# Attention, gated experts, LSTM, feed-forward and capacity-routed experts over 2048 tokens

A Trainium2 kernel in raw Bass, and a series of changes to it. Each change is traced through the code, then its result is given.

The kernel keeps 2048 tokens in SBUF as 16 tiles of 128 rows in `X` and gives each engine its own instruction stream in one block. Sync loads weights and context tiles, and the Tensor engine runs 16 units of a first attention, an eight-expert layer on split operands, 32 units of two further attentions, an LSTM over 64 steps, a feed-forward layer and eight routed experts. The Vector engine does the normalisation, softmax and routing arithmetic, the Scalar engine evacuates PSUM and applies activation functions, and GpSimd prepares constants, adds residuals and issues the indirect DMAs. Buffers are mostly pairs chosen by unit parity. All order between engines comes from named semaphores with counted waits: DMAs add 16 each and compute instructions add 1.

## The inputs

The reference program's inputs, by name, type and shape:

~~~text
x: float32 [32, 64, 128]
ctx_1024: float32 [32, 64, 128]
mask_Bx1x1xS2_ff0: float32 [32, 1, 1, 64]
L0_xattn_w_q: float32 [128, 128]
L0_xattn_b_q: float32 [128]
L0_xattn_w_k: float32 [128, 128]
L0_xattn_b_k: float32 [128]
L0_xattn_w_v: float32 [128, 128]
L0_xattn_b_v: float32 [128]
L0_xattn_w_o: float32 [128, 128]
L0_xattn_b_o: float32 [128]
L0_ffn_shared_gate: float32 [128, 352]
L0_ffn_shared_up: float32 [128, 352]
L0_ffn_shared_down: float32 [352, 128]
L0_ffn_routed_gate: float32 [7, 128, 352]
L0_ffn_routed_up: float32 [7, 128, 352]
L0_ffn_routed_down: float32 [7, 352, 128]
L0_ffn_Wr: float32 [128, 7]
L0_ffn_routing_bias: float32 [7]
L1_xattn_tgt_bias: float32 [1, 1, 64, 64]
L1_xattn_src_wq: float32 [128, 128]
L1_xattn_src_bq: float32 [128]
L1_xattn_src_wk: float32 [128, 128]
L1_xattn_src_bk: float32 [128]
L1_xattn_src_wv: float32 [128, 128]
L1_xattn_src_bv: float32 [128]
L1_xattn_src_wo: float32 [128, 128]
L1_xattn_src_bo: float32 [128]
L1_xattn_tgt_wq: float32 [128, 128]
L1_xattn_tgt_bq: float32 [128]
L1_xattn_tgt_wk: float32 [128, 128]
L1_xattn_tgt_bk: float32 [128]
L1_xattn_tgt_wv: float32 [128, 128]
L1_xattn_tgt_bv: float32 [128]
L1_xattn_tgt_wo: float32 [128, 128]
L1_xattn_tgt_bo: float32 [128]
L1_xattn_lstm_w: float32 [384, 512]
L1_xattn_lstm_b: float32 [512]
L1_xattn_ffn_w1: float32 [128, 512]
L1_xattn_ffn_b1: float32 [512]
L1_xattn_ffn_w2: float32 [512, 128]
L1_xattn_ffn_b2: float32 [128]
L1_ffn_wg: float32 [128, 8]
L1_ffn_w1: float32 [8, 128, 512]
L1_ffn_b1: float32 [8, 512]
L1_ffn_w2: float32 [8, 512, 128]
L1_ffn_b2: float32 [8, 128]
~~~

## The kernel

This version passes the check below. Parts that the changes do not touch are left out, as marked.

~~~python
from contextlib import ExitStack
import concourse.bass as bass
import numpy as np
from concourse import mybir
F32 = mybir.dt.float32
U32 = mybir.dt.uint32
I32 = mybir.dt.int32
F32R = mybir.dt.float32r
ALU = mybir.AluOpType
ACT = mybir.ActivationFunctionType
AX = mybir.AxisListType
P = 128
D = 128
B, S = 32, 64
T = B * S
NT = T // P
H, DK = 16, 8
RG = 4
HR = H // RG
NC = H // 2
E0, HID = 8, 352
NR = E0 - 1
CH = [(0, 128), (128, 128), (256, 96)]
QUAD = 4
NCH = E0 * HID // P
CHUNKS = [(4 * f + e, c) for f in range(E0 // QUAD) for e in range(QUAD) for c in range(3 if e < QUAD - 1 else 2)]
LAST = {e: max(a for a, (x, _) in enumerate(CHUNKS) if x == e) for e in range(E0)}
E1, DFF = 8, 512
NF = DFF // P
CAP = int(1.25 * T / E1)
SL = [(0, 128), (128, 128), (256, 64)]
NSLOT = E1 * CAP
DR = D + 2
NOWHERE = 65536.0
QSCALE = float(DK) ** -0.5
EPS = 1e-5
GRP = T // 512
BURST = 20
WARM_LSTM = 1
BLK = 4
NBLK = S // BLK
NU0, NU1 = NT, 2 * NT
ROUTE_STEPS = 12
GROUPS = [(0, 4), (4, 8), (8, 11), (11, NT)]
ADDED_AT = [4 * hi + 7 for _, hi in GROUPS[:3]]
C_BQ, C_BK, C_BV = [0, 3, 6], [1, 4, 7], [2, 5, 8]
C_BO1, C_BO2 = 9, 10
C_LB, C_F1, C_B1 = 11, 15, 19
N_COLS = C_B1 + E1 * NF
def wait(eng, sem, value):
    if isinstance(value, int) and value <= 0:
        return
    eng.wait_ge(sem, value)
# ... lines 54 to 62 left out
def steps4(eng, n, step):
    for j in range(4):
        step(j, j)
    with eng.Fori(1, n // 4 - 1) as g:
        for j in range(4):
            step(4 * g + j, j)
    for j in range(4):
        step(n - 4 + j, j)
def steps_of_tiles(eng, step):
    def four(g):
        for j in range(4):
            step(4 * g + j, j, 2 * g + j // 2)
# ... lines 75 to 78 left out
def known(v, *values):
    return isinstance(v, int) and v in values
def build(nc, io, out):
    with ExitStack() as ctx:
        def sb(name, shape, dt=F32):
            return ctx.enter_context(nc.sbuf_tensor(name, shape, dt))
        def psum(name, shape):
            return ctx.enter_context(nc.psum_tensor(name, shape, F32))
        def sem(name):
            return ctx.enter_context(nc.semaphore(name))
        slots_in = nc.dram_tensor("slots_in", (NSLOT, DR), F32, kind="Internal").ap()
        x_mid = nc.dram_tensor("x_mid", (T, D), F32, kind="Internal").ap()
        X = sb("X", [P, NT, D])
# ... lines 92 to 97 left out
        XN = big[:, 4096:4096 + NT * DR].rearrange("p (i d) -> p i d", i=NT)
        G = [big[:, i * 512:i * 512 + 512].rearrange("p (t g b) -> p t g b", t=BLK, g=4) for i in range(2)]
# ... lines 100 to 123 left out
        xo = [sb(f"xo{i}", [P, D]) for i in range(2)]
        wat = sb("wat", [P, 12, D])
        wg = sb("wg", [P, E0, HID])
        wu = sb("wu", [P, E0, HID])
# ... lines 128 to 133 left out
        cols = sb("cols", [P, N_COLS])
        rows = sb("rows", [P, 2, D])
        rb = sb("rb", [P, NR])
        msk = sb("msk", [P, NT, S])
# ... lines 138 to 162 left out
        with ExitStack() as parts_only:
            def part(name, n):
                return parts_only.enter_context(nc.sbuf_tensor(name, [P, n], F32R))
            xP = [part(f"xP{i}", T) for i in range(2)]
            wgP = [part(f"wgP{i}", E0 * HID) for i in range(2)]
            wuP = [part(f"wuP{i}", E0 * HID) for i in range(2)]
        b2r = sb("b2r", [P, E1, D])
        Hall = sb("Hall", [P, S, B])
        earlier = sb("earlier", [P, P])
        xsT = [sb(f"xsT{i}", [P, CAP]) for i in range(2)]
        w1s = sb("w1s", [P, E1, DFF])
        w2s = sb("w2s", [P, E1, NF, D])
        hE = [sb(f"hE{i}", [P, NF, CAP]) for i in range(2)]
        lwo = hE[0][:, :, :].rearrange("p c t -> p (c t)")[:, 0:8 * P].rearrange("p (m g) -> p m g", m=2)
        l_bias = sb("l_bias", [P, 4])
        yo = [sb(f"yo{i}", [P, 3, D]) for i in range(2)]
        SC = psum("SC", [P, RG, 512])
        PJ = psum("PJ", [P, 512])
        PT = psum("PT", [P, 2, 512])
        MI = psum("MI", [P, 512])
        TPB = [MI, PJ]
        names = """x_loaded x_rest_loaded first_loaded consts_loaded attn_w_rest expert_w_loaded attn_w_loaded moe0_w_loaded late_w_loaded b2r_loaded zero_ready zero_stored
            prep_done prep_step
            ln_stats ln_newton ln_xn ln_transposed ln_evacuated logits_done logits_copied
            x0_split x_split w_rounded w_split
            proj_done q_ready kexp_ready scores_done biased_done max_done soft_done exp_done
            pt_done pt_copied pv_done recip_done norm_done ot_done ot_copied wo_done xo_ready resid_done
            v_copied fold_done fold_copied l_bias_ready kv_copied g_done g_copied xtm_copied bo_added b2_added x_mid_stored x_mid_loaded
            route_step sig_ready route_done
            gu_done silu_done h_done down_done acc_done
            gates_done o_gate_done tanh_done o_done ab_done c_done tc_done h_ready
            f_done relu_done f2_done f_added rows_transposed rows_evacuated last_evacuated rows_logits rows_copied token_kept
            gate_step gexp_ready onehot_ready count_done slots_ready scattered
            xin_transposed xin_copied e1_done e1_relu_a e1_relu_v e2_done y_biased y_ready
            out_stored""".split()
        s = {n: sem(n) for n in names}
        kv_loaded = [sem(f"kv_loaded{i}") for i in range(2)]
        xin_loaded = [sem(f"xin_loaded{i}") for i in range(E1)]
        y_added = [sem(f"y_added{i}") for i in range(2)]
        N_FIRST, N_CONST, N_MOE, N_LATE = 3, 7, 5, 8
        block = ctx.enter_context(nc.Block())
        @block.sync
        def _(sp):
            x_tiles = io["x"].rearrange("(i p) d -> p i d", p=P)
            sp.dma_start(X[:, 0:4, :], x_tiles[:, 0:4, :]).then_inc(s["x_loaded"], 16)
            for dst, src in ((ident, "ident"), (cols, "cols"), (hm, "hm")):
                sp.dma_start(dst[:, :], io[src]).then_inc(s["first_loaded"], 16)
            sp.dma_start(wat[:, 0:4, :], io["wat"][:, 0:4, :]).then_inc(s["attn_w_loaded"], 16)
            def ctx_tile(i, p):
                sp.dma_start(kvs[p][:, :], io["ctxT"][:, bass.ds(i * P, P)]).then_inc(kv_loaded[p], 16)
            def load0(n, p):
                wait(sp, s["proj_done"], n - 1)
                ctx_tile(n, p)
            load0(0, 0)
            sp.dma_start(X[:, 4:NT, :], x_tiles[:, 4:NT, :]).then_inc(s["x_rest_loaded"], 16)
            load0(1, 1)
            for dst, src in ((rows, "rows"), (small, "small"), (rb, "rb"), (sooner, "sooner"), (wr, "wr"), (wg1, "wg1"),
                             (token, "token")):
                sp.dma_start(dst[:].rearrange("p a b -> p (a b)") if len(dst.shape) == 3 else dst[:, :],
                             io[src]).then_inc(s["consts_loaded"], 16)
            sp.dma_start(wat[:, 4:12, :], io["wat"][:, 4:12, :]).then_inc(s["attn_w_rest"], 16)
            sp.dma_start(wg[:, :, :], io["wg"]).then_inc(s["moe0_w_loaded"], 16)
            sp.dma_start(wu[:, :, :], io["wu"]).then_inc(s["moe0_w_loaded"], 16)
            for c in range(2):
                sp.dma_start(wd[:, :, c, :], io["wd"][:, c * P:c * P + P, :].rearrange("e p d -> p e d")
                             ).then_inc(s["moe0_w_loaded"], 16)
            sp.dma_start(wd[0:96, :, 2, :], io["wd"][:, 256:352, :].rearrange("e p d -> p e d")
                         ).then_inc(s["moe0_w_loaded"], 16)
            with sp.Fori(1, NU0 // 2) as g:
                load0(2 * g, 0)
                load0(2 * g + 1, 1)
            for dst, src in ((lw[:, :, :], io["lw"]), (f1[:, :], io["f1"]),
                             (f2[:, :, :], io["f2"].rearrange("(c p) d -> p c d", p=P)),
                             (msk[0:64, :, :], io["msk"][0]), (msk[64:128, :, :], io["msk"][1]),
                             (tb[0:64, :], io["tb"]), (tb[64:128, :], io["tb"]), (same_b[:, :], io["same_b"])):
                sp.dma_start(dst, src).then_inc(s["late_w_loaded"], 16)
            sp.wait_ge(s["zero_ready"], 1)
            sp.dma_start(slots_in.rearrange("(p r) d -> p (r d)", p=P), zeros).then_inc(s["zero_stored"], 16)
            def ctx_again(i):
                wait(sp, s["proj_done"], NU0 + 2 * i - 1)
                ctx_tile(i, 0)
            def expert_weights(e):
                sp.dma_start(w1s[:, bass.ds(e, 1), :].rearrange("p a f -> p (a f)"),
                             io["e1w1"][bass.ds(e * P, P), :]).then_inc(s["expert_w_loaded"], 16)
                sp.dma_start(w2s[:, bass.ds(e, 1), :, :].rearrange("p a c d -> p (a c) d"),
                             io["e1w2"][bass.ds(e * DFF, DFF), :].rearrange("(c p) d -> p c d", p=P)
                             ).then_inc(s["expert_w_loaded"], 16)
            ctx_again(0)
            sp.wait_ge(s["gu_done"], GRP * NCH)
            for dst, src in ((b2r[:, :, :], "b2r"), (earlier[:, :], "earlier")):
                sp.dma_start(dst, io[src]).then_inc(s["b2r_loaded"], 16)
            sp.wait_ge(s["acc_done"], GRP * E0 + 2)
            sp.dma_start(x_mid.rearrange("(i p) d -> p i d", p=P), X[:, :, :]).then_inc(s["x_mid_stored"], 16)
# ... lines 256 to 277 left out
            for u in range(2):
                sp.wait_ge(y_added[u], 48 * E1 // 2)
        @block.gpsimd
        def _(pool):
            k = [0]
            def link(ins):
                k[0] += 1
                ins.then_inc(s["prep_step"], 1)
                pool.wait_ge(s["prep_step"], k[0])
            pool.memset(zeros, 0.0).then_inc(s["zero_ready"], 1)
            for u in range(4):
                link(pool.memset(vblk[u][:, :, :, :, :], 0.0))
            for u in range(4):
                for h in range(2):
                    link(pool.memset(vblk[u][64 * h:64 * h + 64, :, :, h, DK:DK + 1], 1.0))
            link(pool.memset(warm[:, :], 0.0))
            link(pool.memset(c2[1][:, :], 0.0))
            pool.memset(h_zero[:, :], 0.0).then_inc(s["h_ready"], 1)
            pool.wait_ge(s["first_loaded"], 16 * N_FIRST)
            def scaled(ap, factor):
                link(pool.tensor_scalar(ap, ap, factor, None, ALU.mult))
            for a in range(3):
                scaled(cols[:, C_BQ[a]:C_BQ[a] + 1], QSCALE)
            link(pool.tensor_tensor(cols[:, C_BO1:C_BO1 + 1], cols[:, C_BO1:C_BO1 + 1], cols[:, C_BO2:C_BO2 + 1],
                                    ALU.add))
            scaled(cols[:, C_LB:C_LB + 1], 0.5)
            scaled(cols[:, C_LB + 2:C_LB + 4], 0.5)
            pool.sem_inc(s["prep_done"], 1)
            pool.wait_ge(s["ln_xn"], GRP)
            pool.wait_ge(s["consts_loaded"], 16 * N_CONST)
            for q in range(GRP):
                x4 = X[:, 4 * q:4 * q + 4, :]
                pool.tensor_tensor(x4, x4, rows[:, 0:1, :].broadcast_to([P, 4, D]), ALU.add).then_inc(s["bo_added"], 1)
            pool.wait_ge(s["bo_added"], GRP)
            pool.wait_ge(s["moe0_w_loaded"], 16 * N_MOE)
            def resid(n, p):
                pool.wait_ge(s["xo_ready"], n + 1)
                xt = X[:, bass.ds(n, 1), :].rearrange("p a d -> p (a d)")
                pool.tensor_tensor(xt, xo[p][:, :], xt, ALU.add).then_inc(s["resid_done"], 1)
            def resid2(e, _):
                for u, (w, parts) in enumerate(((wg, wgP), (wu, wuP))):
                    resid(2 * e + u, u)
                    src, hi, lo = w[:, bass.ds(e, 1), :].rearrange("p a k -> p (a k)"), *(
                        part[:, bass.ds(e * HID, HID)] for part in parts)
                    pool.tensor_copy(hi, src).then_inc(s["w_rounded"], 1)
                    pool.wait_ge(s["w_rounded"], 2 * e + u + 1)
                    pool.tensor_tensor(lo, src, hi, ALU.subtract).then_inc(s["w_split"], 1)
            pool.sem_inc(s["resid_done"], 2)
            steps(pool, NU0 // 2, resid2)
            for q in range(1, GRP):
                pool.wait_ge(s["ln_evacuated"], GRP + q + 1)
                pool.tensor_tensor(*(a[:, q * 512:q * 512 + 512] for a in (xP[1], xnT, xP[0])), ALU.subtract
                                   ).then_inc(s["x_split"], 1)
            pool.wait_ge(s["late_w_loaded"], 16 * N_LATE)
            scaled(lw[:, :, 0:P], 0.5)
            scaled(lw[:, :, 2 * P:4 * P], 0.5)
# ... lines 334 to 337 left out
            def kv_copy(i):
                pool.wait_ge(s["proj_done"], NU0 + 2 * i)
                pool.tensor_copy(kvs[1][:, :], xnT[:, bass.ds(i * P, P)]).then_inc(s["kv_copied"], 1)
            def tile(i, more):
                if more:
                    kv_copy(i + 1)
                pool.tensor_copy(xtm.rearrange("p (t b) -> p b t", b=B)[:, bass.ds(2 * i, 2), :],
                                 xnT[:, bass.ds(i * P, P)].rearrange("p (b t) -> p b t", b=2)).then_inc(s["xtm_copied"], 1)
            kv_copy(0)
            pool.wait_ge(s["ln_evacuated"], 3 * GRP)
# ... lines 348 to 352 left out
            pool.wait_ge(s["slots_ready"], 1)
            pool.wait_ge(s["zero_stored"], 16)
            pool.wait_ge(s["token_kept"], 1)
            for i in range(NT):
                pool.indirect_dma_start(slots_in, bass.IndirectOffsetOnAxis(ap=slot[:, i:i + 1], axis=0),
                                        XN[:, i, :], None, bounds_check=NSLOT - 1, oob_is_err=False
                                        ).then_inc(s["scattered"], 16)
            pool.wait_ge(s["out_stored"], 64)
            for e in range(E1):
                p = e % 2
                pool.wait_ge(s["y_ready"], e + 1)
                for c, (_, w) in enumerate(SL):
                    pool.indirect_dma_start(out, bass.IndirectOffsetOnAxis(ap=home[0:w, e, c:c + 1], axis=0),
                                            yo[p][0:w, c, :], None, bounds_check=T - 1, oob_is_err=False,
                                            compute_op=ALU.add).then_inc(y_added[p], 16)
        @block.tensor
        def _(pe):
            pe.wait_ge(s["first_loaded"], 16 * N_FIRST)
            def rows_turned(m, bank):
                pe.wait_ge(s["ln_xn"], m + 1)
                for t in range(4):
                    last = pe.transpose(bank[:, t * P:t * P + P], xn[m % 2][:, t, :], ident[:, :])
                last.then_inc(s["ln_transposed"], 1)
            def route_logits(g):
                pe.wait_ge(s["ln_evacuated"], GRP + g + 1)
                for t in range(4):
                    o, i = 32 * g + 8 * t, 4 * g + t
                    last = pe.matmul(PJ[:, o:o + 8], xnT[:, i * P:i * P + P], wr[:, :], start=True, stop=True)
                last.then_inc(s["logits_done"], 1)
            def proj(a, n, i, p):
# ... lines 383 to 392 left out
                wait(pe, s["kexp_ready"], n)
                xt = xnT[:, bass.ds(i * P, P)]
                pe.matmul(PJ[:, 0:P], wat[:, 4 * a, :], xt, start=True, stop=True)
                pe.matmul(PJ[:, P:2 * P], wat[:, 4 * a + 1, :], kvs[p][:, :], start=True, stop=True)
                pe.matmul(PJ[:, 2 * P:3 * P], kvs[p][:, :], wat[:, 4 * a + 2, :], start=True, stop=True
                          ).then_inc(s["proj_done"], 1)
            def keep_warm(bank, n):
                for _ in range(n):
                    pe.matmul(bank, warm[:, 0:P], warm[:, :], start=True, stop=True)
# ... lines 402 to 418 left out
            def pv(n, p, v):
                pe.wait_ge(s["v_copied"], n + 1)
                for c in range(NC):
                    if c % 4 == 0:
                        pe.wait_ge(s["pt_copied"], 2 * n + 1 + c // 4)
                    for b in range(2):
                        last = pe.matmul(MI[S * b:S * b + S, 18 * c:18 * c + 18], PTs[p][:, c, S * b:S * b + S],
                                         vblk[v][:, c, b, :, :], start=True, stop=True)
                last.then_inc(s["pv_done"], 1)
            def out_t(n, p):
                pe.wait_ge(s["norm_done"], n + 1)
                pe.transpose(MI[:, 0:P], on[p][:, :, :], ident[:, :]).then_inc(s["ot_done"], 1)
            rows_turned(0, MI)
            pe.wait_ge(s["attn_w_loaded"], 16)
            pe.wait_ge(s["prep_done"], 1)
            pe.wait_ge(s["ln_evacuated"], 1)
            def out0(n, p):
                pe.wait_ge(s["ot_copied"], n + 1)
                wait(pe, s["xo_ready"], n)
                pe.matmul(MI[:, P:2 * P], oT[p][:, :], wat[:, 3, :], start=True, stop=True).then_inc(s["wo_done"], 1)
            def step0(n, v):
                p = v % 2
# ... lines 441 to 457 left out
                        pe.wait_ge(s["ln_evacuated"], GRP)
                    wait(pe, s["ot_copied"], n - 1)
                    wait(pe, s["xo_ready"], n - 2)
                    pv(n - 1, 1 - p, (v - 1) % 4)
            proj(0, 0, 0, 0)
            scores(0, 0, "soft_done", 0)
            proj(0, 1, 1, 1)
            rows_turned(1, MI)
            proj(0, 2, 2, 0)
            steps4(pe, NU0, step0)
            probs_t(NU0 - 1, 1)
            pe.wait_ge(s["norm_done"], NU0 - 1)
            out0(NU0 - 3, 1)
            out_t(NU0 - 2, 0)
            pe.wait_ge(s["ot_copied"], NU0 - 1)
            pe.wait_ge(s["xo_ready"], NU0 - 2)
            pv(NU0 - 1, 1, (NU0 - 1) % 4)
            pe.wait_ge(s["kexp_ready"], NU0)
            pe.wait_ge(s["consts_loaded"], 16 * N_CONST)
            rows_turned(GRP, PJ)
            pe.wait_ge(s["norm_done"], NU0)
            out0(NU0 - 2, 0)
            out_t(NU0 - 1, 1)
            route_logits(0)
            out0(NU0 - 1, 1)
            pe.wait_ge(s["moe0_w_loaded"], 16 * N_MOE)
            pe.wait_ge(s["x0_split"], 1)
            for q in range(GRP):
                wait(pe, s["x_split"], q)
                xq = [part[:, q * 512:q * 512 + 512] for part in xP]
                def product(bank, parts, o):
                    pairs = ((0, 0), (0, 1), (1, 0))
                    for j, (a, b) in enumerate(pairs):
                        last = pe.matmul(bank, parts[a][:, o:o + P], xq[b], start=(j == 0), stop=(j == 2))
                    return last
                def down(e):
                    pe.wait_ge(s["h_done"], q * NCH + LAST[e] + 1)
                    pe.wait_ge(s["acc_done"], q * E0 + e + 1)
                    for t in range(4):
                        for c, (_, w) in enumerate(CH):
                            h = hD[e // QUAD] if e % QUAD == QUAD - 1 and c == 2 else hT[e % 2][:, c, :]
                            last = pe.matmul(PT[:, e % 2, t * P:t * P + P], h[0:w, t * P:t * P + P],
                                             wd[0:w, e, c, :], start=(c == 0), stop=(c == 2))
                    last.then_inc(s["down_done"], 1)
# ... lines 502 to 512 left out
                        rows_turned(GRP + 1, MI)
                    elif q == 0 and a == 18:
                        pe.wait_ge(s["ln_evacuated"], GRP + 2)
                        rows_turned(GRP + 2, MI)
                    elif q == 0 and a == 20:
                        pe.wait_ge(s["logits_copied"], 1)
                        route_logits(1)
                    elif q == 0 and a == 21:
                        pe.wait_ge(s["ln_evacuated"], GRP + 3)
                        rows_turned(GRP + 3, MI)
                    elif q == 1 and a == 0:
                        route_logits(2)
                        route_logits(3)
                    elif q and a == 16:
                        pe.wait_ge(s["ln_evacuated"], 2 * GRP + q - 1)
                        rows_turned(2 * GRP + q - 1, MI)
                down(E0 - 1)
            pe.wait_ge(s["prep_done"], 2)
            pe.wait_ge(s["attn_w_rest"], 16)
            pe.wait_ge(s["h_done"], GRP * NCH)
            for u in range(2):
                pe.matmul(SC[:, u, :], wat[:, 7 + 4 * u, :], lw[:, 1, :], start=True, stop=True)
            for g in range(4):
                last = pe.matmul(SC[:, 2, g:g + 1], lw[:, 1, g * P:g * P + P], cols[:, C_BO1:C_BO1 + 1],
                                 start=True, stop=True)
            last.then_inc(s["fold_done"], 1)
            def step1(m, v, i):
                n, p = NU0 + m, v % 2
                if not known(m, NU1 - 2, NU1 - 1):
                    proj(1 + p, n + 2, i + 1, p)
                if not known(m, 0, 1):
                    out_t(n - 2, p)
                if not known(m, 0):
                    probs_t(n - 1, 1 - p)
                if not known(m, NU1 - 1):
                    scores(n + 1, 1 - p, "biased_done", m + 1)
                if not known(m, 0):
# ... lines 550 to 562 left out
            NA = NU0 + NU1
# ... lines 564 to 568 left out
            OG = [MI, PJ]
# ... lines 570 to 577 left out
            def preload(kp, j, copied):
                u = j % 2
                pe.wait_ge(s["g_copied"], copied)
                pe.matmul(SC[:, u, 0:3 * B], ident[:, :], G[kp][:, j, 0:3, :], start=True, stop=False)
                pe.matmul(OG[u][:, 0:B], ident[:, :], G[kp][:, j, 3, :], start=True, stop=False)
            def ffn_in(i, c, bank):
                pe.matmul(bank, f1[:, c * P:c * P + P], Hall[:, 4 * i:4 * i + 4, :], start=True, stop=True
                          ).then_inc(s["f_done"], 1)
            def ffn_out(i, c, bank):
                pe.wait_ge(s["relu_done"], 4 * i + c + 1)
                last = pe.matmul(bank, F1T[i % 2][:, c, :], f2[:, c, :], start=(c == 0), stop=(c == 3))
                if c == 3:
                    last.then_inc(s["f2_done"], 1)
# ... lines 591 to 639 left out
            def lstm_pair(g, more):
                for kp in range(2):
                    for j in range(BLK):
                        lstm_step(2 * g + kp, kp, j, more - kp)
# ... lines 644 to 697 left out
            def expert(e, p):
                expert_mid(e, p)
                if not (isinstance(e, int) and e == E1 - 1):
                    expert_in(e + 1, 1 - p)
                expert_out(e, p)
            pe.wait_ge(s["slots_ready"], 1)
            with pe.Fori(0, 4) as _:
                keep_warm(SC[:, 3, :], BURST)
            pe.wait_ge(s["expert_w_loaded"], 2 * 16 * E1)
            expert_in(0, 0)
            for e in range(E1):
                expert(e, e % 2)
        @block.scalar
        def _(act):
# ... lines 712 to 718 left out
            def q_copy(a, n, p):
                act.wait_ge(s["proj_done"], n + 1)
                act.activation(qT[p][:, :], PJ[:, 0:P], ACT.Identity, bias=cols[:, C_BQ[a]:C_BQ[a] + 1],
                               scale=QSCALE).then_inc(s["q_ready"], 1)
# ... lines 723 to 729 left out
            def exp(n, p):
                act.wait_ge(s["soft_done"], n + 1)
                act.activation(sc[p][:, :, :], sc[p][:, :, :], ACT.Exp).then_inc(s["exp_done"], 1)
            def pt_copy(n, p):
                for h in range(2):
                    act.wait_ge(s["pt_done"], 2 * n + 1 + h)
                    act.activation(PTs[p][:, 4 * h:4 * h + 4, :], PT[:, h, :].rearrange("p (c t) -> p c t", c=4),
                                   ACT.Copy).then_inc(s["pt_copied"], 1)
            def ot_copy(a, n, p):
                act.wait_ge(s["ot_done"], n + 1)
                act.activation(oT[p][:, :], MI[:, 0:P], ACT.Identity, bias=cols[:, C_BV[a]:C_BV[a] + 1]
                               ).then_inc(s["ot_copied"], 1)
            def otm_copy(n, u, i):
                act.wait_ge(s["ot_done"], n + 1)
                act.activation(otm[u].rearrange("p (t b) -> p b t", b=B)[:, bass.ds(2 * i, 2), :],
                               MI[:, 0:P].rearrange("p (b t) -> p b t", b=2), ACT.Identity,
                               bias=cols[:, C_BV[1 + u]:C_BV[1 + u] + 1]).then_inc(s["ot_copied"], 1)
            rows_kept(0, MI)
            def xo_copy(n, p):
                act.wait_ge(s["wo_done"], n + 1)
                act.wait_ge(s["resid_done"], n + 1)
                act.activation(xo[p][:, :], MI[:, P:2 * P], ACT.Copy).then_inc(s["xo_ready"], 1)
# ... lines 752 to 778 left out
            def route_exp(a, b, count):
                act.wait_ge(s["route_step"], count)
                act.activation(r1[:, a:b, 0:NR], r1[:, a:b, 0:NR], ACT.Exp, scale=-1.0).then_inc(s["sig_ready"], 1)
# ... lines 782 to 815 left out
            def g_copy(k, kp, g):
                act.wait_ge(s["g_done"], BLK * k + g + 1)
                act.activation(G[kp][:, :, g, :], SC[:, 2 + g % 2 if k == 0 else 2, 0:P].rearrange("p (t b) -> p t b", t=BLK), ACT.Identity,
                               bias=l_bias[:, g:g + 1]).then_inc(s["g_copied"], 1)
            def relu(i, c, bank):
                act.wait_ge(s["f_done"], 4 * i + c + 1)
                act.activation(F1T[i % 2][:, c, :], bank, ACT.Relu, bias=cols[:, C_F1 + c:C_F1 + c + 1]
                               ).then_inc(s["relu_done"], 1)
# ... lines 824 to 853 left out
            def xin_copy(e, p):
                act.wait_ge(s["xin_transposed"], e + 1)
                act.activation(xsT[p][:, :], PT[:, p, 0:CAP], ACT.Copy).then_inc(s["xin_copied"], 1)
            def expert(e, p):
                wait(act, s["e2_done"], e - 1)
                for c in (0, 2):
                    act.wait_ge(s["e1_done"], NF * e + c + 1)
                    act.activation(hE[p][:, c, :], SC[:, c, 0:CAP], ACT.Relu,
                                   bias=cols[:, bass.ds(C_B1 + NF * e + c, 1)]).then_inc(s["e1_relu_a"], 1)
                if not (isinstance(e, int) and e == E1 - 1):
                    xin_copy(e + 1, 1 - p)
            def y_scale(e, p):
                act.wait_ge(s["y_biased"], e + 1)
                for c, (_, w) in enumerate(SL):
                    last = act.activation(yo[p][0:w, c, :], yo[p][0:w, c, :], ACT.Copy, scale=xin[e][0:w, c, D:D + 1])
                last.then_inc(s["y_ready"], 1)
# ... lines 870 to 876 left out
        def _(dve):
            dve.wait_ge(s["x_loaded"], 16)
            newton = [0]
            def link(ins):
                newton[0] += 1
                ins.then_inc(s["ln_newton"], 1)
                dve.wait_ge(s["ln_newton"], newton[0])
            def moments(a, b):
                link(dve.tensor_tensor(mean[:, a:b], st[:, a:b, 1], st[:, a:b, 4], ALU.add))
                link(dve.tensor_scalar(mean[:, a:b], mean[:, a:b], 0.5, None, ALU.mult))
                link(dve.tensor_tensor(nw[:, a:b], st[:, a:b, 1], st[:, a:b, 4], ALU.subtract))
                link(dve.scalar_tensor_tensor(nw[:, a:b], nw[:, a:b], 0.25, nw[:, a:b], ALU.mult, ALU.mult))
            def variance(a, b):
                link(dve.tensor_tensor(var[:, a:b], st[:, a:b, 2], st[:, a:b, 5], ALU.add))
                link(dve.scalar_tensor_tensor(var[:, a:b], var[:, a:b], 1.0 / D, nw[:, a:b], ALU.mult, ALU.add))
                link(dve.tensor_scalar(var[:, a:b], var[:, a:b], EPS, None, ALU.add))
            def first_guess(a, b):
                link(dve.tensor_scalar(guess[:, a:b], var[:, a:b].bitcast(I32), 1, None, ALU.logical_shift_right))
                link(dve.tensor_scalar(rstd[:, a:b].bitcast(I32), guess[:, a:b], -1.0, float(0x5F3759DF), ALU.mult,
                                       ALU.add))
            def refine(a, b):
                link(dve.scalar_tensor_tensor(nw[:, a:b], rstd[:, a:b], -0.5, rstd[:, a:b], ALU.mult, ALU.mult))
                link(dve.tensor_tensor(nw[:, a:b], nw[:, a:b], var[:, a:b], ALU.mult))
                link(dve.scalar_tensor_tensor(rstd[:, a:b], nw[:, a:b], 1.5, rstd[:, a:b], ALU.add, ALU.mult))
            def rsqrt(a, b):
                moments(a, b)
                variance(a, b)
                first_guess(a, b)
                for _ in range(3):
                    refine(a, b)
            def stats(a, b):
                for i in range(a, b):
                    dve.bn_stats(st[:, i, :], X[:, i, :]).then_inc(s["ln_stats"], 1)
            def normalise(m):
                wait(dve, s["ln_transposed"], m - 1)
                for t in range(4):
                    i = 4 * (m % GRP) + t
                    last = dve.tensor_scalar(xn[m % 2][:, t, :], X[:, i, :], mean[:, i:i + 1], rstd[:, i:i + 1],
                                             ALU.subtract, ALU.mult)
                last.then_inc(s["ln_xn"], 1)
            def front(a, n, p):
                dve.wait_ge(s["q_ready"], n + 1)
                dve.wait_ge(s["v_copied"], n + 1)
                wait(dve, s["scores_done"], n - 1)
                k_in = PJ[:, P:2 * P].unsqueeze(1).broadcast_to([P, HR, P])
                alone = hm[:, :].unsqueeze(2).broadcast_to([P, HR, P])
                dve.scalar_tensor_tensor(kexp[p][:, :, :], k_in, cols[:, C_BK[a]:C_BK[a] + 1], alone, ALU.add, ALU.mult
                ).then_inc(s["kexp_ready"], 1)
            def soft(a, n, p, bias, between=None):
# ... lines 926 to 929 left out
                if a == 0:
# ... lines 931 to 935 left out
                    dve.wait_ge(s["max_done"], n + 1)
                    dve.tensor_tensor(t4, ps, mx[p][:, :].rearrange("p (r j) -> p r j", r=RG).unsqueeze(3).broadcast_to(
                        [P, RG, HR, S]), ALU.subtract).then_inc(s["soft_done"], 1)
                else:
                    wait(dve, s["pt_done"], 2 * (n - 1))
                    dve.tensor_tensor(t4, ps, bias.broadcast_to([P, H, S]).rearrange("p (r j) k -> p r j k", r=RG), ALU.add
                                      ).then_inc(s["biased_done"], 1)
                    if between is not None:
                        between()
                    dve.wait_ge(s["biased_done"], n - NU0 + 1)
                    dve.tensor_reduce(mx[p][:, :], t, AX.X, ALU.max).then_inc(s["max_done"], 1)
                    dve.wait_ge(s["max_done"], n + 1)
                    dve.tensor_tensor(t, t, mx[p][:, :].unsqueeze(2).broadcast_to([P, H, S]), ALU.subtract
                                      ).then_inc(s["soft_done"], 1)
            def norm(n, p):
                dve.wait_ge(s["pv_done"], n + 1)
                o = MI[:, 0:18 * NC].rearrange("p (h d) -> p h d", h=H)
                dve.reciprocal(rs[p][:, :].unsqueeze(2), o[:, :, DK:DK + 1]).then_inc(s["recip_done"], 1)
                dve.wait_ge(s["recip_done"], n + 1)
                wait(dve, s["ot_done"], n - 1)
                dve.tensor_tensor(on[p][:, :, :], o[:, :, 0:DK], rs[p][:, :].unsqueeze(2).broadcast_to([P, H, DK]),
                                  ALU.mult).then_inc(s["norm_done"], 1)
            stats(0, 4)
            dve.wait_ge(s["ln_stats"], 4)
            rsqrt(0, 4)
            normalise(0)
            dve.wait_ge(s["x_rest_loaded"], 16)
            stats(4, NT)
            dve.wait_ge(s["ln_stats"], NT)
            moments(4, NT)
            variance(4, NT)
            first_guess(4, NT)
            dve.wait_ge(s["prep_done"], 1)
            front(0, 0, 0)
            for _ in range(3):
                refine(4, NT)
            normalise(1)
            front(0, 1, 1)
            def step0(n, v):
                p = v % 2
                soft(0, n, p, None)
                if not known(n, 0, 1):
                    norm(n - 2, p)
                if not known(n, NU0 - 2, NU0 - 1):
                    front(0, n + 2, p)
# ... lines 981 to 1000 left out
            def rlink(ins):
                routed[0] += 1
                ins.then_inc(s["route_step"], 1)
                dve.wait_ge(s["route_step"], routed[0])
            dve.wait_ge(s["consts_loaded"], 16 * N_CONST)
            def route_in(a, b, count):
                dve.wait_ge(s["logits_done"], b // 4)
                dve.tensor_copy(lg[:, a:b, :], PJ[:, 8 * a:8 * b].rearrange("p (i e) -> p i e", e=8)
                                ).then_inc(s["logits_copied"], 1)
                dve.wait_ge(s["logits_copied"], count)
                rlink(dve.tensor_tensor(r1[:, a:b, 0:NR], lg[:, a:b, 0:NR], rb[:, :].unsqueeze(1).broadcast_to([P, b - a, NR]),
                                        ALU.mult))
                rlink(dve.tensor_scalar(r1[:, a:b, 0:NR], r1[:, a:b, 0:NR], -88.0, None, ALU.max))
            def route_sigmoid(a, b, count):
# ... lines 1015 to 1017 left out
                pr = r2[:, a:b, 0:NR]
                p_j = pr.unsqueeze(2).broadcast_to([P, b - a, NR, NR])
                p_e = pr.unsqueeze(3).broadcast_to([P, b - a, NR, NR])
                dve.tensor_tensor(ra[:, a:b, :, :], p_j, p_e, ALU.is_gt)
                rlink(dve.tensor_tensor(rbf[:, a:b, :, :], p_j, p_e, ALU.is_equal))
            def route_rank(a, b):
                flat = rbf[:, a:b, :, :].rearrange("p i e j -> p i (e j)")
                rlink(dve.tensor_tensor(flat, flat, before.unsqueeze(1).broadcast_to([P, b - a, NR * NR]), ALU.mult))
                rlink(dve.tensor_tensor(ra[:, a:b, :, :], ra[:, a:b, :, :], rbf[:, a:b, :, :], ALU.add))
            def route_weights(a, b):
# ... lines 1028 to 1032 left out
                rlink(dve.tensor_tensor(r4[:, a:b, 0:NR], r3[:, a:b, 0:NR],
                                        v2[:, a:b].unsqueeze(2).broadcast_to([P, b - a, NR]), ALU.mult))
            def root_of(a, b, at):
                if at == 10:
# ... lines 1037 to 1045 left out
            def between(q, a):
# ... lines 1047 to 1076 left out
                root_of(4 * q - 4, 4 * q, a)
            dve.wait_ge(s["zero_stored"], 16)
            dve.sem_inc(s["acc_done"], 2)
            for q in range(GRP):
                def acc(e):
# ... lines 1082 to 1084 left out
                    if e == 0:
                        x4 = X[:, 4 * q:4 * q + 4, :].rearrange("p a d -> p (a d)")
                        dve.tensor_tensor(x4, PT[:, e % 2, :], x4, ALU.add).then_inc(s["acc_done"], 1)
                        return
                    for t in range(4):
                        xt = X[:, 4 * q + t, :]
                        last = dve.scalar_tensor_tensor(xt, PT[:, e % 2, t * P:t * P + P], r4[:, 4 * q + t, e - 1:e], xt,
                                                        ALU.mult, ALU.add)
                    last.then_inc(s["acc_done"], 1)
# ... lines 1094 to 1107 left out
            stats(12, NT)
            dve.wait_ge(s["late_w_loaded"], 16 * N_LATE)
            dve.wait_ge(s["fold_done"], 1)
            dve.tensor_tensor(l_bias[:, :], SC[:, 2, 0:4], cols[:, C_LB:C_LB + 4], ALU.add).then_inc(s["l_bias_ready"], 1)
            def step1(m, v, i):
                n, p = NU0 + m, v % 2
                soft(1 + p, n, p, tb[:, :].unsqueeze(1) if p else msk[:, bass.ds(i, 1), :],
                     lambda: known(m, 0, 1) or norm(n - 2, p))
                if not known(m, NU1 - 2, NU1 - 1):
                    front(1 + p, n + 2, p)
# ... lines 1118 to 1125 left out
            def add_tile(i, bank):
                dve.wait_ge(s["f2_done"], i + 1)
                xt = X[:, i, :]
                dve.tensor_tensor(xt, bank, xt, ALU.add).then_inc(s["f_added"], 1)
            def tile_stats(i):
                dve.wait_ge(s["f_added"], i + 1)
                dve.bn_stats(st[:, i, :], X[:, i, :]).then_inc(s["ln_stats"], 1)
            def row(i):
                return dve.tensor_scalar(XN[:, i, 0:D], X[:, i, :], mean[:, i:i + 1], rstd[:, i:i + 1],
                                         ALU.subtract, ALU.mult)
# ... lines 1136 to 1163 left out
            for t in range(S):
# ... lines 1165 to 1176 left out
                if t < NT // 2:
                    x2 = X[:, 2 * t:2 * t + 2, :]
                    dve.tensor_tensor(x2, x2, rows[:, 1:2, :].broadcast_to([P, 2, D]), ALU.add).then_inc(s["b2_added"], 1)
                elif t >= 11 and t % 4 == 3:
                    if t == 11:
# ... lines 1182 to 1202 left out
            def link(ins):
                k[0] += 1
                ins.then_inc(s["gate_step"], 1)
                dve.wait_ge(s["gate_step"], k[0])
            def wide(v):
                return v[:, :].unsqueeze(2).broadcast_to([P, NT, E1])
            dve.wait_ge(s["rows_copied"], 4)
            link(dve.tensor_reduce(v1[:, :], lg[:, :, :], AX.X, ALU.max))
# ... lines 1211 to 1216 left out
            link(dve.tensor_tensor(r4[:, :, :], r2[:, :, :], wide(v1), ALU.is_ge))
            link(dve.tensor_tensor(r4[:, :, :], r4[:, :, :], rev.unsqueeze(1).broadcast_to([P, NT, E1]), ALU.mult))
            link(dve.tensor_reduce(v2[:, :], r4[:, :, :], AX.X, ALU.max))
            dve.tensor_tensor(r3[:, :, :], r4[:, :, :], wide(v2), ALU.is_equal).then_inc(s["onehot_ready"], 1)
# ... lines 1221 to 1231 left out
            link(dve.tensor_reduce(r1[:, 0, :], PT[:, 0, 0:P].rearrange("p (i e) -> p e i", i=NT), AX.X, ALU.add))
            link(dve.tensor_tensor(r5[:, :, :], r5[:, :, :], r1[:, 0:1, :].broadcast_to([P, NT, E1]), ALU.add))
            link(dve.tensor_tensor(r5[:, :, :], r5[:, :, :], r3[:, :, :], ALU.mult))
            link(dve.tensor_reduce(v2[:, :], r5[:, :, :], AX.X, ALU.add))
            link(dve.tensor_tensor(r4[:, :, :], r3[:, :, :], ebase.unsqueeze(1).broadcast_to([P, NT, E1]), ALU.mult))
            link(dve.tensor_reduce(v3[:, :], r4[:, :, :], AX.X, ALU.add))
            link(dve.tensor_scalar(v4[:, :], v2[:, :], CAP - 0.5, None, ALU.is_lt))
# ... lines 1239 to 1243 left out
            def expert(e, p):
# ... lines 1245 to 1248 left out
                for c in (1, 3):
                    dve.wait_ge(s["e1_done"], NF * e + c + 1)
                    dve.tensor_scalar(hE[p][:, c, :], SC[:, c, 0:CAP], cols[:, bass.ds(C_B1 + NF * e + c, 1)], 0.0,
                                      ALU.add, ALU.max).then_inc(s["e1_relu_v"], 1)
                dve.wait_ge(s["e2_done"], e + 1)
# ... lines 1254 to 1257 left out
                dve.tensor_tensor(yo[p][0:64, 2:3, :], TPB[p][0:64, 2 * P:3 * P].unsqueeze(1), bias[0:64, :, :],
                                  ALU.add).then_inc(s["y_biased"], 1)
            dve.wait_ge(s["b2r_loaded"], 16)
            for e in range(E1):
                expert(e, e % 2)
def kernel(**inputs):
# ... lines 1264 to 1321 left out
    for name, arr in io.items():
        arr = _np.ascontiguousarray(arr)
        arrays[f"in_{name}"] = arr
        aps[name] = nc.dram_tensor(f"in_{name}", arr.shape, _mybir.dt.from_np(arr.dtype), kind="ExternalInput").ap()
    out = nc.dram_tensor("out_dram", (T, D), F32, kind="ExternalOutput").ap()
# ... lines 1327 to 1330 left out
~~~

## The check

Each version is built for the chip and then run in the instruction-level simulator with its race detector on. The run must end, and the outputs must be finite and agree with the reference within bounds. A version can fail by a data race (a PSUM bank conflict among them), a semaphore race, a deadlock, NaN or inf, wrong values, a read of memory that it has not written, or a refusal by the build. The simulator fills memory that was never written with NaN and refuses most reads of bytes that still belong to an earlier tile.

## Change 1, to the kernel above

~~~diff
--- before.py
+++ after.py
@@ -473,7 +473,6 @@
             pe.wait_ge(s["xo_ready"], NU0 - 2)
             pv(NU0 - 1, 1, (NU0 - 1) % 4)
             pe.wait_ge(s["kexp_ready"], NU0)
-            pe.wait_ge(s["consts_loaded"], 16 * N_CONST)
             rows_turned(GRP, PJ)
             pe.wait_ge(s["norm_done"], NU0)
             out0(NU0 - 2, 0)
@@ -528,7 +527,6 @@
                         rows_turned(2 * GRP + q - 1, MI)
                 down(E0 - 1)
             pe.wait_ge(s["prep_done"], 2)
-            pe.wait_ge(s["attn_w_rest"], 16)
             pe.wait_ge(s["h_done"], GRP * NCH)
             for u in range(2):
                 pe.matmul(SC[:, u, :], wat[:, 7 + 4 * u, :], lw[:, 1, :], start=True, stop=True)
~~~

The change deletes the Tensor engine's wait on `consts_loaded` before `rows_turned(GRP, PJ)` and its wait on `attn_w_rest` before the fold matmuls. Two things are to be checked: whether another chain of waits orders the load of `wr` before `route_logits(0)`, and whether another chain of waits orders the load of `wat[:, 4:12, :]` before the matmuls that read `wat[:, 7 + 4 * u, :]`.

`wr` is one of the seven DMAs that increment `consts_loaded`. GpSimd waits for `16 * N_CONST`, 112, before `pool.sem_inc(s["resid_done"], 2)` and before any `resid`. On the Scalar engine `xo_copy` waits for `resid_done` at `n + 1`, so every `xo_ready` increment follows that `sem_inc`. The Tensor engine still waits for `xo_ready` at `NU0 - 2`, 14, ahead of `rows_turned(GRP, PJ)` and `route_logits(0)`. By then `wr` has landed.

Sync issues the load of `wat[:, 4:12, :]` directly ahead of the load of `wg`. Both span 128 partitions, so each runs on the same 16 DMA engines. The Trainium skill's page on DMA states that a semaphore increment is a strongly ordered write, landing only after every earlier write from its engine.

The Tensor engine waits for `moe0_w_loaded` at `16 * N_MOE`, 80, before its loop over `q`. Five loads of 16 make 80, so all 16 engines have posted for `wg`, behind their shares of `wat[:, 4:12, :]`. The fold matmuls, which read slices 7 and 11, come later on that queue. Both orders hold.

Verdict: it passes the check.

Result: the version passed the check.

## Change 2, to the kernel above

~~~diff
--- before.py
+++ after.py
@@ -305,14 +305,12 @@
             pool.sem_inc(s["prep_done"], 1)
             pool.wait_ge(s["ln_xn"], GRP)
             pool.wait_ge(s["consts_loaded"], 16 * N_CONST)
-            for q in range(GRP):
-                x4 = X[:, 4 * q:4 * q + 4, :]
-                pool.tensor_tensor(x4, x4, rows[:, 0:1, :].broadcast_to([P, 4, D]), ALU.add).then_inc(s["bo_added"], 1)
-            pool.wait_ge(s["bo_added"], GRP)
             pool.wait_ge(s["moe0_w_loaded"], 16 * N_MOE)
             def resid(n, p):
+                xt = X[:, bass.ds(n, 1), :].rearrange("p a d -> p (a d)")
+                pool.tensor_tensor(xt, xt, rows[:, 0, :], ALU.add).then_inc(s["bo_added"], 1)
+                pool.wait_ge(s["bo_added"], n + 1)
                 pool.wait_ge(s["xo_ready"], n + 1)
-                xt = X[:, bass.ds(n, 1), :].rearrange("p a d -> p (a d)")
                 pool.tensor_tensor(xt, xo[p][:, :], xt, ALU.add).then_inc(s["resid_done"], 1)
             def resid2(e, _):
                 for u, (w, parts) in enumerate(((wg, wgP), (wu, wuP))):
~~~

The change moves the add of `rows[:, 0, :]` into `X` from a loop over four-tile groups into `resid`, one tile per call. Two things are to be checked: whether every other access to a tile of `X` is ordered before its bias add or after its `resid_done`, and whether `bo_added`, now incremented once per `resid` call, matches the wait for `n + 1` in every iteration.

GpSimd passes `pool.wait_ge(s["ln_xn"], GRP)` before its first `resid`. `normalise` reads tile `4 * (m % GRP) + t`, so four increments of `ln_xn` mean that all 16 tiles have been read for the first normalisation. The bias add only moves later on the same queue, so those reads stay in front of it, and `rows` stays covered by the wait on `consts_loaded`. At the other end, `resid_done` is incremented by the add of `xo[p]`, which runs after the bias add of that tile. Work ordered behind `resid_done` still finds both terms in the tile.

`resid2` calls `resid(2 * e + u, u)` for `u` of 0 and 1, with `NU0 // 2`, 8, as its trip count, so `n` goes from 0 to 15. Call `n` makes increment number `n + 1` of `bo_added` and then waits for exactly `n + 1`. The next call's increment is issued only behind that wait.

The bias add precedes the wait on `xo_ready`, and `pool.sem_inc(s["resid_done"], 2)` still lets the first two `xo_copy` calls go ahead, so no circle of waits arises.

Verdict: it passes the check.

Result: the version passed the check.

## Change 3, on top of change 2

~~~diff
--- before.py
+++ after.py
@@ -181,7 +181,7 @@
         PT = psum("PT", [P, 2, 512])
         MI = psum("MI", [P, 512])
         TPB = [MI, PJ]
-        names = """x_loaded x_rest_loaded first_loaded consts_loaded attn_w_rest expert_w_loaded attn_w_loaded moe0_w_loaded late_w_loaded b2r_loaded zero_ready zero_stored
+        names = """x_loaded first_loaded consts_loaded expert_w_loaded attn_w_loaded moe0_w_loaded late_w_loaded b2r_loaded zero_ready zero_stored
             prep_done prep_step
             ln_stats ln_newton ln_xn ln_transposed ln_evacuated logits_done logits_copied
             x0_split x_split w_rounded w_split
@@ -214,13 +214,13 @@
                 wait(sp, s["proj_done"], n - 1)
                 ctx_tile(n, p)
             load0(0, 0)
-            sp.dma_start(X[:, 4:NT, :], x_tiles[:, 4:NT, :]).then_inc(s["x_rest_loaded"], 16)
+            sp.dma_start(X[:, 4:NT, :], x_tiles[:, 4:NT, :]).then_inc(s["x_loaded"], 16)
             load0(1, 1)
             for dst, src in ((rows, "rows"), (small, "small"), (rb, "rb"), (sooner, "sooner"), (wr, "wr"), (wg1, "wg1"),
                              (token, "token")):
                 sp.dma_start(dst[:].rearrange("p a b -> p (a b)") if len(dst.shape) == 3 else dst[:, :],
                              io[src]).then_inc(s["consts_loaded"], 16)
-            sp.dma_start(wat[:, 4:12, :], io["wat"][:, 4:12, :]).then_inc(s["attn_w_rest"], 16)
+            sp.dma_start(wat[:, 4:12, :], io["wat"][:, 4:12, :]).then_inc(s["attn_w_loaded"], 16)
             sp.dma_start(wg[:, :, :], io["wg"]).then_inc(s["moe0_w_loaded"], 16)
             sp.dma_start(wu[:, :, :], io["wu"]).then_inc(s["moe0_w_loaded"], 16)
             for c in range(2):
@@ -311,6 +311,7 @@
                 pool.tensor_tensor(xt, xt, rows[:, 0, :], ALU.add).then_inc(s["bo_added"], 1)
                 pool.wait_ge(s["bo_added"], n + 1)
                 pool.wait_ge(s["xo_ready"], n + 1)
+                xt = X[:, bass.ds(n, 1), :].rearrange("p a d -> p (a d)")
                 pool.tensor_tensor(xt, xo[p][:, :], xt, ALU.add).then_inc(s["resid_done"], 1)
             def resid2(e, _):
                 for u, (w, parts) in enumerate(((wg, wgP), (wu, wuP))):
@@ -526,7 +527,7 @@
                         rows_turned(2 * GRP + q - 1, MI)
                 down(E0 - 1)
             pe.wait_ge(s["prep_done"], 2)
-            pe.wait_ge(s["attn_w_rest"], 16)
+            pe.wait_ge(s["attn_w_loaded"], 32)
             pe.wait_ge(s["h_done"], GRP * NCH)
             for u in range(2):
                 pe.matmul(SC[:, u, :], wat[:, 7 + 4 * u, :], lw[:, 1, :], start=True, stop=True)
@@ -957,7 +958,7 @@
             dve.wait_ge(s["ln_stats"], 4)
             rsqrt(0, 4)
             normalise(0)
-            dve.wait_ge(s["x_rest_loaded"], 16)
+            dve.wait_ge(s["x_loaded"], 32)
             stats(4, NT)
             dve.wait_ge(s["ln_stats"], NT)
             moments(4, NT)
~~~

The change merges `x_rest_loaded` into `x_loaded` and `attn_w_rest` into `attn_w_loaded`, waits for 32 where the second loads are needed, and rebuilds `xt` in `resid`. Two things are to be checked: whether `x_loaded` at 16 implies that all of `X[:, 0:4, :]` has landed, and whether `attn_w_loaded` at 16 implies that all of `wat[:, 0:4, :]` has landed.

Sync starts the load of `X[:, 0:4, :]` and later that of `X[:, 4:NT, :]` with no wait between them: `load0(0, 0)` hands -1 to `wait`, which returns. Both now add 16 to `x_loaded`, and both span 128 partitions, so each posts one increment from each of 16 DMA engines. The Vector engine opens with `dve.wait_ge(s["x_loaded"], 16)` and then runs `stats(0, 4)`.

Sixteen increments need not be those of the first load. Eight engines that have finished both loads give 16 while the other eight have landed nothing. The Trainium skill's DMA page describes this for two DMAs in flight on one semaphore. `stats(0, 4)` can then read partitions of `X` that have not arrived.

The two `wat` loads share `attn_w_loaded` in the same way, since `load0(1, 1)` passes 0, so the Tensor engine's wait at 16 is a second fault. It is met later: `rows_turned(0, MI)` stands before it and needs `normalise(0)`, which follows the `x_loaded` wait. The semaphore race on `x_loaded` comes first.

Verdict: it fails with a semaphore race.

Result: the version failed with a semaphore race.

~~~text
SemaphoreRace: DVE (I-6001) waits for semaphore $100 x_loaded >= 16, which can be met by SP (I-52) (incremented it to 16) and also by SP (I-58) (incremented it to 32): on hardware the wait may pass after either.
~~~

## Change 4, on top of change 1

~~~diff
--- before.py
+++ after.py
@@ -181,7 +181,7 @@
         PT = psum("PT", [P, 2, 512])
         MI = psum("MI", [P, 512])
         TPB = [MI, PJ]
-        names = """x_loaded x_rest_loaded first_loaded consts_loaded attn_w_rest expert_w_loaded attn_w_loaded moe0_w_loaded late_w_loaded b2r_loaded zero_ready zero_stored
+        names = """x_loaded first_loaded consts_loaded expert_w_loaded attn_w_loaded moe0_w_loaded late_w_loaded b2r_loaded zero_ready zero_stored
             prep_done prep_step
             ln_stats ln_newton ln_xn ln_transposed ln_evacuated logits_done logits_copied
             x0_split x_split w_rounded w_split
@@ -214,13 +214,13 @@
                 wait(sp, s["proj_done"], n - 1)
                 ctx_tile(n, p)
             load0(0, 0)
-            sp.dma_start(X[:, 4:NT, :], x_tiles[:, 4:NT, :]).then_inc(s["x_rest_loaded"], 16)
+            sp.dma_start(X[:, 4:NT, :], x_tiles[:, 4:NT, :]).then_inc(s["x_loaded"], 16)
             load0(1, 1)
             for dst, src in ((rows, "rows"), (small, "small"), (rb, "rb"), (sooner, "sooner"), (wr, "wr"), (wg1, "wg1"),
                              (token, "token")):
                 sp.dma_start(dst[:].rearrange("p a b -> p (a b)") if len(dst.shape) == 3 else dst[:, :],
                              io[src]).then_inc(s["consts_loaded"], 16)
-            sp.dma_start(wat[:, 4:12, :], io["wat"][:, 4:12, :]).then_inc(s["attn_w_rest"], 16)
+            sp.dma_start(wat[:, 4:12, :], io["wat"][:, 4:12, :]).then_inc(s["attn_w_loaded"], 16)
             sp.dma_start(wg[:, :, :], io["wg"]).then_inc(s["moe0_w_loaded"], 16)
             sp.dma_start(wu[:, :, :], io["wu"]).then_inc(s["moe0_w_loaded"], 16)
             for c in range(2):
@@ -473,6 +473,7 @@
             pe.wait_ge(s["xo_ready"], NU0 - 2)
             pv(NU0 - 1, 1, (NU0 - 1) % 4)
             pe.wait_ge(s["kexp_ready"], NU0)
+            pe.wait_ge(s["consts_loaded"], 16 * N_CONST)
             rows_turned(GRP, PJ)
             pe.wait_ge(s["norm_done"], NU0)
             out0(NU0 - 2, 0)
@@ -527,6 +528,7 @@
                         rows_turned(2 * GRP + q - 1, MI)
                 down(E0 - 1)
             pe.wait_ge(s["prep_done"], 2)
+            pe.wait_ge(s["attn_w_loaded"], 32)
             pe.wait_ge(s["h_done"], GRP * NCH)
             for u in range(2):
                 pe.matmul(SC[:, u, :], wat[:, 7 + 4 * u, :], lw[:, 1, :], start=True, stop=True)
@@ -957,7 +959,7 @@
             dve.wait_ge(s["ln_stats"], 4)
             rsqrt(0, 4)
             normalise(0)
-            dve.wait_ge(s["x_rest_loaded"], 16)
+            dve.wait_ge(s["x_loaded"], 32)
             stats(4, NT)
             dve.wait_ge(s["ln_stats"], NT)
             moments(4, NT)
~~~

The change counts both `X` loads on `x_loaded` and both `wat` loads on `attn_w_loaded`, with waits for 32, and adds a Tensor engine wait on `consts_loaded`. Two things are to be checked: whether `attn_w_loaded` at 32 orders the load of `wat[:, 4:12, :]` before the fold matmuls, and whether `x_loaded` at 16 identifies the completed load of `X[:, 0:4, :]` before `stats(0, 4)`.

The loads of `wat[:, 0:4, :]` and `wat[:, 4:12, :]` each add 16 to `attn_w_loaded`, so 32 is their full sum. The wait at 32 stands before the fold matmuls and passes only when both loads have landed, slices 7 and 11 included. That order holds.

`x_loaded` also receives 16 from each of two loads, `X[:, 0:4, :]` and `X[:, 4:NT, :]`. Between their issues sync has `load0(0, 0)`, whose count of -1 makes `wait` return, so both can be in flight together. Each covers 128 partitions on 16 DMA engines, one increment per engine. At `dve.wait_ge(s["x_loaded"], 16)` the count can be made of two increments from each of eight engines and none from the other eight. `stats(0, 4)` would then read partitions of `X[:, 0:4, :]` that are still in flight, which is a semaphore race.

The Tensor engine's earlier `pe.wait_ge(s["attn_w_loaded"], 16)` has the same fault with the two `wat` loads. It lies behind `rows_turned(0, MI)`, which needs `normalise(0)` and so the `x_loaded` wait, which is met first.

Verdict: it fails with a semaphore race.

Result: the version failed with a semaphore race.

~~~text
SemaphoreRace: DVE (I-5982) waits for semaphore $100 x_loaded >= 16, which can be met by SP (I-52) (incremented it to 16) and also by SP (I-58) (incremented it to 32): on hardware the wait may pass after either.
~~~

## Change 5, on top of change 2

~~~diff
--- before.py
+++ after.py
@@ -293,7 +293,7 @@
             link(pool.memset(warm[:, :], 0.0))
             link(pool.memset(c2[1][:, :], 0.0))
             pool.memset(h_zero[:, :], 0.0).then_inc(s["h_ready"], 1)
-            pool.wait_ge(s["first_loaded"], 16 * N_FIRST)
+            pool.wait_ge(s["consts_loaded"], 16 * N_CONST)
             def scaled(ap, factor):
                 link(pool.tensor_scalar(ap, ap, factor, None, ALU.mult))
             for a in range(3):
@@ -304,13 +304,13 @@
             scaled(cols[:, C_LB + 2:C_LB + 4], 0.5)
             pool.sem_inc(s["prep_done"], 1)
             pool.wait_ge(s["ln_xn"], GRP)
-            pool.wait_ge(s["consts_loaded"], 16 * N_CONST)
+            pool.tensor_tensor(X[:, :, :], X[:, :, :], rows[:, 0:1, :].broadcast_to([P, NT, D]), ALU.add
+                               ).then_inc(s["bo_added"], 1)
+            pool.wait_ge(s["bo_added"], 1)
             pool.wait_ge(s["moe0_w_loaded"], 16 * N_MOE)
             def resid(n, p):
+                pool.wait_ge(s["xo_ready"], n + 1)
                 xt = X[:, bass.ds(n, 1), :].rearrange("p a d -> p (a d)")
-                pool.tensor_tensor(xt, xt, rows[:, 0, :], ALU.add).then_inc(s["bo_added"], 1)
-                pool.wait_ge(s["bo_added"], n + 1)
-                pool.wait_ge(s["xo_ready"], n + 1)
                 pool.tensor_tensor(xt, xo[p][:, :], xt, ALU.add).then_inc(s["resid_done"], 1)
             def resid2(e, _):
                 for u, (w, parts) in enumerate(((wg, wgP), (wu, wuP))):
~~~

The change makes GpSimd wait on `consts_loaded` instead of `first_loaded` before scaling `cols`, and replaces the per-tile bias adds in `resid` with one add over `X`. Two things are to be checked: whether sync can issue all the `consts_loaded` DMAs without progress that depends on `prep_done`, and whether the load of `cols` is ordered before the `scaled` calls.

Ahead of the seven `consts_loaded` DMAs, sync issues the loads of `X`, `ident`, `cols`, `hm` and `wat[:, 0:4, :]`, plus `load0(0, 0)` and `load0(1, 1)`. Their counts for `proj_done` are -1 and 0, and `wait` returns for values up to 0. The first count above 0 comes in `sp.Fori(1, NU0 // 2)`, behind all seven. So `consts_loaded` reaches 112 with no progress that needs `prep_done`.

`cols` is issued before `rows`, and both span 128 partitions, so each runs on the same 16 DMA engines. The Trainium skill's DMA page states that an increment lands only after every earlier write from its engine. The value 112 needs all 16 increments of `rows`, each behind that engine's share of `cols`. The `scaled` calls find `cols` loaded.

The same wait covers `rows` for the single bias add, which comes later on the GpSimd queue. That add follows `ln_xn` at `GRP`, after the first normalisation's reads of `X`. It makes one increment of `bo_added`, and the wait for 1 puts it before every add in `resid`.

Verdict: it passes the check.

Result: the version passed the check.
